# A change to a kernel

A Trainium2 kernel in raw Bass. Each change is traced through the code before it is run; then its result is given, and at the end why.

## The inputs

The reference program's inputs, by name, type and shape:

~~~text
x: float32 [3125, 128]
src: int32 [53125]
dst: int32 [53125]
edge_attr_64: float32 [53125, 64]
edge_weight1: float32 [53125, 1]
L0_gnn_W1: float32 [128, 128]
L0_gnn_a_src1: float32 [4, 32]
L0_gnn_a_dst1: float32 [4, 32]
L0_gnn_b1: float32 [128]
L0_gnn_W2: float32 [128, 128]
L0_gnn_a_src2: float32 [4, 32]
L0_gnn_a_dst2: float32 [4, 32]
L0_gnn_b2: float32 [128]
L1_gnn_W: float32 [128, 128]
L1_gnn_b: float32 [128]
L2_gnn_Wl: float32 [128, 128]
L2_gnn_bl: float32 [128]
L2_gnn_Wr: float32 [128, 128]
L2_gnn_br: float32 [128]
L2_gnn_We: float32 [64, 128]
L2_gnn_att: float32 [4, 32]
L2_gnn_bias_out: float32 [128]
L2_gnn_gn_weight: float32 [128]
L2_gnn_gn_bias: float32 [128]
L2_gnn_gn_mean_scale: float32 [128]
L3_gnn_Wq: float32 [128, 128]
L3_gnn_bq: float32 [128]
L3_gnn_Wk: float32 [128, 128]
L3_gnn_bk: float32 [128]
L3_gnn_Wv: float32 [128, 128]
L3_gnn_bv: float32 [128]
L3_gnn_Wo: float32 [128, 128]
L3_gnn_bo: float32 [128]
~~~

## The kernel

This version passes the check below. Parts that the changes do not touch are left out, as marked.

~~~python
from contextlib import ExitStack
import concourse.bass as bass
from concourse import mybir
ALU = mybir.AluOpType
ACT = mybir.ActivationFunctionType
AX_X = mybir.AxisListType.X
F32 = mybir.dt.float32
I32 = mybir.dt.int32
BF16 = mybir.dt.bfloat16
P = 128
NODES = 3125
EDGES = 53125
D = 128
ED = 64
NP = 125
NI = NODES // NP
GT = 16
TILES = -(-EDGES // (P * GT)) * GT
GROUPS = TILES // GT
QT = 4
# ... lines 21 to 27 left out
NEG = 0.2
# ... lines 29 to 32 left out
VROW = 256
assert NP * NI == NODES and TILES == ACOL // P * GT and GROUPS % 2 == 0 and NCOL + P <= ACOL
GAT1, GAT2, GCN, GATV2, ATTN = range(5)
SOFTMAX = (GAT1, GAT2, GATV2, ATTN)
LN_OF = {GAT1: 0, GCN: 1, GATV2: 2, ATTN: 3}
HEADS = {GAT1: 4, GAT2: 4, GATV2: 4, ATTN: 8}
TF = {GAT1: 136, GAT2: 136, GCN: 128, GATV2: 256, ATTN: 384}
ZR = 27
WP = 12
ROWF = {GAT1: 132, GAT2: 132, GCN: 128, GATV2: 128, ATTN: 256}
WINF = {GAT1: WP, GAT2: WP, GATV2: 128, ATTN: 128}
VOFF = {GAT1: 0, GAT2: 0, GCN: 0, GATV2: 0, ATTN: 128}
C_ID, C_IOTA, C_SAME, C_HM4, C_HM8, C_HX4, C_HX8, C_HZ, C_SZ4, C_SM4, C_SD, C_SZ8, C_DB, C_END = (
# ... lines 46 to 52 stand in the diff
    def at(self, phase, n):
        return sum(self.totals.get(q, 0) for q in range(phase)) + n
def some(n):
    return not isinstance(n, int) or n > 0
class Group:
    def __init__(self, g, par, half):
        self.g, self.par, self.half = g, par, half
class Path:
    def __init__(self, tiles, nodes, added, softmax_adds, gcn_adds):
        self.tiles, self.nodes, self.added = tiles, nodes, added
# ... lines 63 to 73 left out
def build(nc, x_in, src_idx, dst_tile, dst_first, quarter_first, quarter_last, dst_last, dst_last_prev, dst_flat, edge_attr, edge_attr_t,
          edge_weight, weights, w_edge, vectors, bias_rows, consts, out):
    with ExitStack() as ctx:
        def sb(name, shape, dt=F32):
            return ctx.enter_context(nc.sbuf_tensor(name, shape, dt))
        def sem(name):
            return ctx.enter_context(nc.semaphore(name))
# ... lines 81 to 90 left out
        vring = sb("gathered_rows", [P, 2 * GT, VROW])
        oh_mem = sb("one_hot", [P, 3 * GT // 2 * P])
        ohT = sb("one_hot_t", [P, 2, 4 * P])
        tq_sb = sb("edge_features", [P, 2, 4 * P])
        win = sb("window_rows", [P, 8, D])
        ering = sb("edge_attr_ring", [P, 2, GT * ED])
# ... lines 97 to 102 left out
        ident_b = sb("identity", [P, P], BF16)
        s_sb = sb("scores", [P, P])
# ... lines 105 to 136 left out
        cst = sb("constants", [P, C_END])
        wts = sb("weights", [P, 11, D])
        we = sb("w_edge", [ED, D])
        vec = sb("vectors", [P, 13])
        brow = sb("bias_rows", [P, R_END])
# ... lines 142 to 146 left out
        att_col = sb("att_cols", [P, 2, 4])
# ... lines 148 to 155 left out
        oh = oh_mem[:, 0:GT * P].bitcast(BF16).rearrange("p (a b) -> p a b", b=P)
        oh_wide = oh_mem[:, GT * P:3 * GT // 2 * P].rearrange("p (s e) -> p s e", s=2)
        oh_gcn = oh_mem[:, 0:2 * QT * P].rearrange("p (s e) -> p s e", s=2)
        ohT_b = ohT[:, 0, :].bitcast(BF16).rearrange("p (s e) -> p s e", s=2)
        win_b = win[:, :, :].rearrange("p a b -> p (a b)").bitcast(BF16)[:, 0:2 * GT * WP].rearrange(
# ... lines 161 to 163 left out
        kt_sb = ering[:, :, 4 * P:8 * P]
# ... lines 165 to 170 left out
        def temp(par, n, w=1):
            at = (par * 8 + n) * CH
            return vflat[:, at:at + w * CH]
        ident = cst[:, C_ID:C_ID + P]
        tq_flat = tq_sb[:, :, :].rearrange("p s e -> p (s e)")
        end_pen_r = end_pen[:, :].rearrange("p (g e) -> p g e", e=P)[:, :, ::-1]
        psum = [ctx.enter_context(nc.psum_tensor(f"bank{b}", [P, 512], F32)) for b in range(8)]
        b_oht, b_feat, b_keys, b_small, b_sum0, b_sum1, b_e, b_w = psum
        b_sum = (b_sum0, b_sum1)
        p_score, p_chunk = b_small[:, 0:128], b_small[:, 128:256]
# ... lines 181 to 192 stand in the diff
        setup = sem("dve_setup")
        narrow_known = sem("narrow_known")
        drel_made = sem("dst_relative_made")
        waited = sem("waited_apart")
# ... lines 197 to 210 left out
        deg_turned = signal("degree_transposed", {GCN: 1})
        deg_made = signal("degree", {GCN: 2})
        deg_root = signal("degree_root", {GCN: 1})
        idx_copied = signal("src_index_copied", {q: GROUPS for q in ALL})
        rows_in = [[signal(f"rows_gathered{a}{b}", {q: 64 * GROUPS // 2 for q in ALL}) for b in range(4)]
                   for a in range(2)]
        win_in = [signal(f"window_loaded{k}", per_group(16)) for k in range(GT)]
        ea_in = [signal(f"edge_attr_loaded{s}", {GCN: 16 * GROUPS // 2, GATV2: 32 * GROUPS}) for s in range(2)]
        oh_made = signal("one_hot_made", {**per_group(4), GCN: 8 * GROUPS})
# ... lines 220 to 230 stand in the diff
        last_turned = signal("last_max_transposed", per_group(1))
        last_copied = signal("last_max_copied", per_group(1))
        carry_made = signal("carry_made", per_group(1))
        carry_out = signal("carry_shifted_made", per_group(3))
        carry_turned = signal("carry_transposed", per_group(1))
        shift_part = signal("shift_without_next", per_group(1))
        shift_made = signal("shift_made", per_group(1))
        diff_made = signal("diff_made", per_group(2))
# ... lines 239 to 250 left out
        resc_copied = signal("rescale_copied", per_group(2))
# ... lines 252 to 301 left out
        def _(sp):
# ... lines 303 to 315 left out
            sp.dma_start(we[:, :], w_edge[:, :]).then_inc(loaded, 16)
            sp.dma_start(brow[:, :], bias_rows[0:1, :].to_broadcast([P, R_END])).then_inc(loaded, 16)
# ... lines 318 to 327 left out
            def layers(path):
                W, added = path.nodes, path.added
# ... lines 330 to 341 left out
                                sp.dma_start(w, tab[:, s, :, ROWF[q]:TF[q]]).then_inc(tab_stored[s], 16)
                def windows(gr):
                    n = GT // path.tiles
# ... lines 345 to 350 stand in the diff
                    def body(gr, before):
                        starts = windows(gr)
                        if q in (GAT1, GAT2):
                            if some(gr.g * 4 - 4):
# ... lines 355 to 366 stand in the diff
                                if some(gr.g * 16):
                                    sp.wait_ge(win_in[n].sem, win_in[n].at(q, gr.g * 16))
                                sp.dma_start(slot, wtab[q][bass.ds(starts[n], W), :]).then_inc(win_in[n].sem, 16)
                    each_group(sp, body)
                def load_edge_attr(q):
                    def body(gr, before):
                        if some(gr.g * 4 - 4):
                            sp.wait_ge(agg_mm.sem, agg_mm.at(q, gr.g * 4 - 4))
                        v = edge_attr[:, bass.ds(gr.g * (GT * ED), GT * ED)]
                        sp.dma_start(ering[:, gr.par, :], v).then_inc(ea_in[gr.par].sem, 16)
# ... lines 377 to 382 stand in the diff
                        load_edge_attr(q)
                sp.wait_ge(res_added.sem, res_added.at(ATTN, NB))
                sp.dma_start(out.rearrange("(p i) f -> p i f", i=NI), x[0:NP, :, :]).then_inc(out_stored, 16)
# ... lines 386 to 388 left out
            with sp.If(all_narrow > 0):
                layers(NARROW)
# ... lines 391 to 393 left out
        def _(pool):
            pool.wait_ge(loaded, 16 * LOADS)
            def layers(path):
                W, added = path.nodes, path.added
                for q in ALL:
                    pool.wait_ge(tab_stored[0], tab_count(q, TC - 1, 0))
                    pool.wait_ge(tab_stored[1], tab_count(q, TC - 1, 1))
                    def body(gr, before):
                        for b in range(4):
                            if some(gr.half * 64):
                                pool.wait_ge(rows_in[gr.par][b].sem, rows_in[gr.par][b].at(q, gr.half * 64))
                        if some(gr.g):
                            pool.wait_ge(idx_copied.sem, idx_copied.at(q, gr.g))
                        nc.gpsimd.tensor_copy(idx[:, gr.par, :], idx_all[:, bass.ds(gr.g * GT, GT)]).then_inc(
                            idx_copied.sem, 1)
                        pool.wait_ge(idx_copied.sem, idx_copied.at(q, gr.g + 1))
                        for k in range(GT):
                            if k % QT == 0:
                                used = agg_mm if q == GCN else msg_made
                                if some(gr.g * 4 - 8 + k // QT + 1):
                                    pool.wait_ge(used.sem, used.at(q, gr.g * 4 - 8 + k // QT + 1))
                                    pool.sem_inc(waited, 1)
# ... lines 416 to 427 left out
        def _(pe):
            mm, tr = nc.tensor.matmul, nc.tensor.transpose
# ... lines 430 to 437 left out
            def layers(path):
                W, added = path.nodes, path.added
                def turn_hidden(q):
                    for b in range(NB):
# ... lines 442 to 445 left out
                        for j, i in enumerate(batch(b)):
                            last = tr(bank[:, j * NP:(j + 1) * NP], hn[:, i % 8, :], ident[0:NP, 0:NP])
                        last.then_inc(hn_turned.sem, 1)
                def table(q):
# ... lines 450 to 458 left out
                    for i in range(NI):
                        if some(i - 1):
                            pe.wait_ge(tab_made.sem, tab_made.at(q, i - 1))
                        bank = (b_keys, b_e)[i % 2]
                        mm(bank[0:NP, 0:TF[q]], hT[:, i:NODES:NI], rhs, start=True, stop=True).then_inc(tab_mm.sem, 1)
# ... lines 464 to 488 stand in the diff
                            if some(gr.g * 2):
# ... lines 490 to 535 stand in the diff
                            pe.wait_ge(wm_low.sem, wm_low.at(q, gr.g + 1))
                        pe.wait_ge(oh_widened.sem, oh_widened.at(q, gr.g * 4 + u + 1))
                        if some(sums_free(path, u, gr.g, path.softmax_adds)):
                            pe.wait_ge(added.sem, added.at(q, sums_free(path, u, gr.g, path.softmax_adds)))
                        for j in range(QT):
                            mm(sums_of(path, u, j, ZR)[0], msg[:, u % 2, j, :], oh_wide[:, u % 2, j * P:j * P + W],
                               start=j == 0 or path is WIDE, stop=j == QT - 1 or path is WIDE)
                        for j in range(QT):
                            k = QT * u + j
                            last = mm(sums_of(path, u, j, ZR)[1], wm[:, gr.par, k, :], oh[:, gr.par * GT + k, 0:W],
# ... lines 546 to 552 stand in the diff
                        pe.wait_ge(bwd_made.sem, bwd_made.at(q, gr.g + 1))
                        pe.sem_inc(waited, 1)
                        tr(p_last[:, 0:TH], fwd[0:TH, P - 1:P], ident[0:TH, 0:TH])
                        tr(p_first[:, 0:TH], bwd[0:TH, 0:1], ident[0:TH, 0:TH]).then_inc(last_turned.sem, 1)
                    def turn_carry(gr):
                        pe.wait_ge(carry_out.sem, carry_out.at(q, gr.g * 3 + 3))
                        pe.sem_inc(waited, 1)
                        tr(p_carry[0:TH, :], cshift[:, 0:TH], ident[0:1, 0:1])
                        tr(p_own[0:TH, :], rrow[:, 0:TH], ident[0:1, 0:1])
                        tr(p_next[0:TH, :], rnext[:, 0:TH], ident[0:1, 0:1]).then_inc(carry_turned.sem, 1)
                    def turn_weights(gr):
                        if some(gr.g - 1):
                            pe.wait_ge(wm_rest.sem, wm_rest.at(q, gr.g - 1))
                        if some(gr.g * 4 - 4):
                            pe.wait_ge(msg_made.sem, msg_made.at(q, gr.g * 4 - 4))
                            pe.sem_inc(waited, 1)
                        if q != ATTN:
                            pe.wait_ge(mend_made.sem, mend_made.at(q, gr.g + 1))
                            pe.sem_inc(waited, 1)
                            tr(p_wm[gr.par][:, 64:128], mend[0:TH, :], ident[0:TH, 0:TH])
                        pe.wait_ge(wexp_made.sem, wexp_made.at(q, gr.g + 1))
                        pe.sem_inc(waited, 1)
                        tr(p_wm[gr.par][:, 0:TH], wexp[0:TH, 0:P], ident[0:TH, 0:TH]).then_inc(w_turned.sem, 1)
                        hx = C_HX8 if q == ATTN else C_HX4
                        mm(p_resc, cst[0:TH, hx:hx + P], wexp[0:TH, P:P + 1], start=True, stop=True)
# ... lines 578 to 590 stand in the diff
                                aggregate(before, u)
# ... lines 592 to 597 stand in the diff
                        pe.wait_ge(ea_in[gr.par].sem, ea_in[gr.par].at(q, gr.half * 16 + 16))
                        for u in range(4):
                            pe.wait_ge(rows_in[gr.par][u].sem, rows_in[gr.par][u].at(q, gr.half * 64 + 64))
                            pe.wait_ge(oh_made.sem, oh_made.at(q, gr.g * 8 + 2 * u + 2))
                            if some(sums_free(path, u, gr.g, path.gcn_adds)):
                                pe.wait_ge(added.sem, added.at(q, sums_free(path, u, gr.g, path.gcn_adds)))
                            for j in range(QT):
                                mm(sums_of(path, u, j, ED)[0], vring[:, gr.par * GT + QT * u + j, 0:D],
                                   oh_gcn[:, u % 2, j * P:j * P + W],
                                   start=j == 0 or path is WIDE, stop=j == QT - 1 or path is WIDE)
                            for j in range(QT):
                                k = QT * u + j
                                last = mm(sums_of(path, u, j, ED)[1], ering[:, gr.par, ED * k:ED * (k + 1)],
                                          ohT[:, u % 2, j * P:j * P + W],
                                          start=j == 0 or path is WIDE, stop=j == QT - 1 or path is WIDE)
                            last.then_inc(agg_mm.sem, 1)
# ... lines 614 to 616 left out
                def node_products(q):
                    pe.wait_ge(added.sem, added.at(q, path.softmax_adds * GROUPS))
                    for c in range(NCH):
# ... lines 620 to 623 left out
                        if q == GATV2:
                            mm(mb[0:ED, :], cst[0:ZR, C_SD:C_SD + ED], z, start=True, stop=True).then_inc(fin_deg.sem, 1)
# ... lines 626 to 641 left out
                def turn_residual(q):
# ... lines 643 to 650 left out
                    for b in range(NB):
# ... lines 652 to 654 left out
                        for j, i in enumerate(batch(b)):
                            o = bank[0:NP, j * D:(j + 1) * D]
                            if q == ATTN:
                                last = mm(o, acc[:, i:NODES:NI], wt(W_O), start=True, stop=True)
                            else:
                                last = tr(o, acc[:, i:NODES:NI], ident)
                        last.then_inc(res_turned.sem, 1)
                def degrees(q):
                    for i in range(NI):
                        last = tr(b_w[0:NP, 9 * i:9 * i + 9], zacc[0:9, i:NODES:NI], ident[0:9, 0:9])
# ... lines 665 to 695 left out
        def _(act):
            func = nc.scalar.activation
            act.wait_ge(loaded, 16 * LOADS)
            def layers(path):
                W, added = path.nodes, path.added
                def normalize(q):
# ... lines 702 to 704 left out
                    for i in range(NI):
                        if some(i // TB - 1):
                            act.wait_ge(hn_turned.sem, hn_turned.at(q, i // TB - 1))
                        func(hn[:, i % 8, :], x[0:NP, i, :], ACT.Relu, bias=lnv[0:NP, 3, i:i + 1],
                             scale=lnv[0:NP, 2, i:i + 1]).then_inc(hn_made.sem, 1)
                def table(q):
                    for i in range(NI):
# ... lines 712 to 721 left out
                        if q == GCN:
                            func(o, bank[0:NP, 0:TF[q]], ACT.Copy, scale=norm[0:NP, 1, i:i + 1]).then_inc(tab_made.sem, 1)
                        else:
                            func(o, bank[0:NP, 0:TF[q]], ACT.Copy).then_inc(tab_made.sem, 1)
                def softmax_pass(q):
                    H = HEADS[q]
                    TH = H * GT
                    def widen(gr, t):
                        if some(gr.g * 4 + t - 1):
                            act.wait_ge(agg_mm.sem, agg_mm.at(q, gr.g * 4 + t - 1))
                        func(oh_wide[:, t % 2, :].rearrange("p (j n) -> p j n", j=QT)[:, :, 0:W],
                             oh[:, gr.par * GT + 4 * t:gr.par * GT + 4 * t + 4, 0:W], ACT.Copy).then_inc(
                            oh_widened.sem, 1)
# ... lines 735 to 761 stand in the diff
                        act.wait_ge(diff_made.sem, diff_made.at(q, gr.g * 2 + 2))
                        if some(gr.g):
                            act.wait_ge(resc_mm.sem, resc_mm.at(q, gr.g))
                        func(wexp[0:TH, :], diff[0:TH, :], ACT.Exp).then_inc(wexp_made.sem, 1)
                        if before is not None:
                            widen(before, 3)
# ... lines 768 to 770 left out
                        func(wm[:, gr.par, :, 0:8], p_wm[gr.par].rearrange("p (h k) -> p k h", k=GT),
                             ACT.Copy).then_inc(wm_hi.sem, 1)
# ... lines 773 to 776 left out
                        func(resc[:, gr.par, 0:1], p_resc, ACT.Copy).then_inc(resc_copied.sem, 1)
                        func(resc[0:ZR, gr.par, 1:2], p_rescz, ACT.Identity, bias=cst[0:ZR, C_DB:C_DB + 1]).then_inc(resc_copied.sem, 1)
                        act.wait_ge(wm_rest.sem, wm_rest.at(q, gr.g + 1))
                        func(wm[:, gr.par, :, 9:17], wrest[:, :].rearrange("p (h k) -> p k h", k=GT),
                             ACT.Copy).then_inc(wm_mid.sem, 1)
# ... lines 782 to 846 left out
        def _(dve):
# ... lines 848 to 869 left out
            for n, f in ((0, 1.0), (1, -NEG)):
                v.tensor_scalar(att_rep[:, n, :], cst[:, C_SAME:C_SAME + P], vec[:, V_ATT:V_ATT + 1], f,
                                ALU.mult, ALU.mult)
                last = v.tensor_scalar(att_col[:, n, :], cst[:, C_HM4:C_HM4 + 4], vec[:, V_ATT:V_ATT + 1], f,
# ... lines 874 to 900 left out
            for n, w in ((0, W_1), (1, W_2)):
# ... lines 902 to 904 left out
                last = v.tensor_copy(gat_wrep[:, n, :], b_oht[:, 256 * n + 128:256 * n + 256])
            last.then_inc(prepared, 1)
            def layers(path):
                W, added = path.nodes, path.added
                def statistics(q):
                    for i in range(NI):
                        last = v.bn_stats(stat[0:NP, i, :], x[0:NP, i, :])
                    link(last)
                    for i in range(NI):
                        last = v.bn_aggr(mv[0:NP, i, :], stat[0:NP, i, :])
# ... lines 915 to 938 left out
                def split_windows(q):
                    for c in range(TC):
# ... lines 941 to 945 left out
                        part = [wsplit[:, s, :, 4 * n:4 * n + 4] for n in range(3)]
# ... lines 947 to 958 left out
                def windows(gr):
                    n = GT // path.tiles
                    firsts = qfirst if path is NARROW else dfirst
                    dve.load(regs[0:n], firsts[0:1, bass.ds(gr.g * n, n)])
                    return [dve.snap(r, min_val=0, max_val=NODES) for r in regs[0:n]]
# ... lines 964 to 967 left out
                def softmax_pass(q):
                    H = HEADS[q]
                    TH = H * GT
# ... lines 971 to 973 left out
                    def messages(gr, u):
                        rows = vring[:, gr.par * GT + QT * u:gr.par * GT + QT * (u + 1), off:off + D]
                        w = p_wm[gr.par][:, 0:TH].rearrange("p (h k) -> p k h", k=GT)[:, QT * u:QT * (u + 1), :]
                        if q == ATTN:
                            rows = rows.rearrange("e k (d h) -> e k d h", h=H)
                            w = w.unsqueeze(2).to_broadcast([P, QT, D // H, H])
                            o = msg[:, u % 2, :, :].rearrange("e k (d h) -> e k d h", h=H)
                        else:
                            rows = rows.rearrange("e k (h c) -> e k h c", h=H)
# ... lines 983 to 986 left out
                        dve.wait_ge(rows_in[gr.par][u].sem, rows_in[gr.par][u].at(q, gr.half * 64 + 64))
                        if some(gr.g * 4 + u - 1):
                            dve.wait_ge(agg_mm.sem, agg_mm.at(q, gr.g * 4 + u - 1))
                        v.tensor_tensor(o, rows, w, ALU.mult).then_inc(msg_made.sem, 1)
                    def accumulate(gr, u, starts):
                        A, n = path.softmax_adds, QT // path.tiles
                        if u == 0:
                            dve.wait_ge(resc_copied.sem, resc_copied.at(q, gr.g * 2 + 2))
# ... lines 995 to 997 left out
                            v.tensor_tensor(a0, a0, resc[:, gr.par, 0:1], ALU.mult).then_inc(added.sem, 1)
                            v.tensor_tensor(z0, z0, resc[0:ZR, gr.par, 1:2], ALU.mult).then_inc(added.sem, 1)
                        dve.wait_ge(agg_mm.sem, agg_mm.at(q, gr.g * 4 + u + 1))
                        for j in range(n):
                            i = gr.g * A + 2 + 2 * (n * u + j)
                            sa, sz = sums_of(path, u, j, ZR)
                            aw, zw = acc[:, bass.ds(starts[n * u + j], W)], zacc[:, bass.ds(starts[n * u + j], W)]
                            dve.wait_ge(added.sem, added.at(q, i - 1))
# ... lines 1006 to 1017 stand in the diff
                            dve.wait_ge(rows_in[gr.par][3].sem, rows_in[gr.par][3].at(q, gr.half * 64 + 64))
                            for b in range(3):
                                dve.wait_ge(rows_in[gr.par][b].sem, rows_in[gr.par][b].at(q, gr.half * 64 + 64))
                            v.tensor_tensor(hk(s_tmp[:, 0:TH]), p_score[:, 0:TH].rearrange("p (k h) -> p h k", h=H),
                                            vring[:, gr.par * GT:(gr.par + 1) * GT, D:D + 4].rearrange("p k h -> p h k"),
                                            ALU.add).then_inc(score_sum.sem, 1)
                            dve.wait_ge(score_sum.sem, score_sum.at(q, gr.g + 1))
                            if some(gr.g):
                                dve.wait_ge(chunk_in.sem, chunk_in.at(q, gr.g))
                            v.scalar_tensor_tensor(out=s_sb[:, 0:TH], in0=s_tmp[:, 0:TH], scalar=NEG,
                                                   in1=s_tmp[:, 0:TH], op0=ALU.mult, op1=ALU.max).then_inc(
                                score_out.sem, 1)
                    def carry(gr):
                        pen = bass.ds(gr.g * P, P)
                        dve.wait_ge(chunk_in.sem, chunk_in.at(q, gr.g + 1))
                        if some(gr.g):
                            dve.wait_ge(last_turned.sem, last_turned.at(q, gr.g))
                        v.tensor_tensor_scan(fwd[0:TH, :], start_pen[0:TH, pen], p_chunk[0:TH, :], -BIG,
                                             ALU.add, ALU.max).then_inc(fwd_made.sem, 1)
                        dve.wait_ge(fwd_made.sem, fwd_made.at(q, gr.g + 1))
                        v.tensor_tensor_scan(bwd[0:TH, ::-1], end_pen[0:TH, pen], fwd[0:TH, ::-1], -BIG,
                                             ALU.add, ALU.max).then_inc(bwd_made.sem, 1)
                    def row_pens(gr):
                        if some(gr.g):
                            dve.wait_ge(own_made.sem, own_made.at(q, gr.g))
                        v.tensor_copy(row_pen_h[:, 0:H * (GT + 1)].rearrange("p (h k) -> p h k", h=H),
                                      row_pen[:, bass.ds(gr.g, 1), :].to_broadcast([1, H, GT + 1])).then_inc(
                            pens_made.sem, 1)
                        v.tensor_copy(hk(back_pen_h[:, 0:TH]),
                                      back_pen[:, bass.ds(gr.g, 1), :].to_broadcast([1, H, GT])).then_inc(
                            pens_made.sem, 1)
                    def rows(gr):
                        tiles = bass.ds(gr.g * GT, GT)
# ... lines 1051 to 1073 left out
                        v.tensor_tensor(hk(rnext[:, 0:TH])[:, :, 0:GT - 1], hk(rrow[:, 0:TH])[:, :, 1:GT],
                                        cont_pen[:, bass.ds(gr.g * GT + 1, GT - 1)].unsqueeze(1).to_broadcast(
                                            [1, H, GT - 1]), ALU.add).then_inc(carry_out.sem, 1)
                    def weigh(gr):
                        pen = bass.ds(gr.g * P, P)
                        dve.wait_ge(carry_turned.sem, carry_turned.at(q, gr.g + 1))
                        v.scalar_tensor_tensor(out=shift[0:TH, :], in0=first_pen[0:TH, pen], scalar=p_own[0:TH, :],
                                               in1=bwd[0:TH, :], op0=ALU.add, op1=ALU.max).then_inc(shift_part.sem, 1)
                        dve.wait_ge(shift_part.sem, shift_part.at(q, gr.g + 1))
                        v.scalar_tensor_tensor(out=shift[0:TH, :], in0=last_pen[0:TH, pen], scalar=p_next[0:TH, :],
                                               in1=shift[0:TH, :], op0=ALU.add, op1=ALU.max).then_inc(shift_made.sem, 1)
# ... lines 1085 to 1087 left out
                        v.tensor_tensor(diff[0:TH, 0:P], p_chunk[0:TH, :], shift[0:TH, :], ALU.subtract).then_inc(
# ... lines 1089 to 1091 left out
                        if q != ATTN:
                            if some(gr.g):
                                dve.wait_ge(w_turned.sem, w_turned.at(q, gr.g))
                            v.tensor_tensor(mend[0:TH, :], shift[0:TH, :], is_end[0:TH, pen], ALU.mult).then_inc(
# ... lines 1096 to 1103 left out
                                        ALU.subtract).then_inc(wm_rest.sem, 1)
                    def split_low(gr):
                        dve.wait_ge(wm_mid.sem, wm_mid.at(q, gr.g + 1))
                        mid = wm[:, gr.par, :, 9:17]
# ... lines 1108 to 1123 stand in the diff
                            step(gr)
                            if before is not None:
                                accumulate(before, u, starts)
                        split_low(gr)
                    def tail(gr):
                        starts = windows(gr)
# ... lines 1130 to 1135 left out
                    dve.wait_ge(added.sem, added.at(q, path.softmax_adds * GROUPS))
                def gcn_pass(q):
                    def body(gr, before):
                        starts = windows(gr)
                        n = QT // path.tiles
                        def accumulate(u):
                            dve.wait_ge(agg_mm.sem, agg_mm.at(q, gr.g * 4 + u + 1))
                            for j in range(n):
# ... lines 1144 to 1148 left out
                                v.tensor_tensor(aw, aw, sa, ALU.add).then_inc(added.sem, 1)
                                if some(i):
                                    dve.wait_ge(added.sem, added.at(q, i))
                                v.tensor_tensor(ewn, ewn, se, ALU.add).then_inc(added.sem, 1)
# ... lines 1153 to 1232 left out
                def residual(q):
                    for b in range(NB):
# ... lines 1235 to 1240 left out
                        if q == GCN:
                            for j in range(n):
# ... lines 1243 to 1245 left out
                                last = v.scalar_tensor_tensor(out=x[0:NP, i0 + j, :], in0=temp(0, j)[0:NP, 0:D],
                                                              scalar=0.0, in1=x[0:NP, i0 + j, :], op0=ALU.max,
                                                              op1=ALU.add)
                        elif q == ATTN:
# ... lines 1250 to 1254 left out
                            last = v.tensor_tensor(xs, xs, t, ALU.add)
                        else:
                            last = v.tensor_tensor(xs, xs, got, ALU.add)
# ... lines 1258 to 1316 left out
def kernel(**inputs):
# ... lines 1318 to 1320 left out
    arr = {k: np.ascontiguousarray(a) for k, a in inputs.items()}
# ... lines 1322 to 1328 left out
    cst = np.zeros((P, C_END), np.float32)
# ... lines 1330 to 1341 left out
    cst[0:ZR, C_SZ8:C_SZ8 + P] = z == f[None, :] % 8
    cst[0:ZR, C_DB:C_DB + 1] = z == 8
    w = np.concatenate([
        arr["L0_gnn_W1"], arr["L0_gnn_W1"].T, arr["L0_gnn_W2"], arr["L0_gnn_W2"].T, arr["L1_gnn_W"],
        arr["L2_gnn_Wl"], arr["L2_gnn_Wr"], arr["L3_gnn_Wk"].T, arr["L3_gnn_Wv"].T, arr["L3_gnn_Wq"].T,
        arr["L3_gnn_Wo"].T], axis=1)
    vec = np.stack([arr[n].reshape(-1) for n in (
        "L0_gnn_a_src1", "L0_gnn_a_dst1", "L0_gnn_b1", "L0_gnn_a_src2", "L0_gnn_a_dst2", "L0_gnn_b2",
# ... lines 1350 to 1356 stand in the diff
        "dst_tile": dst.reshape(TILES, P).T,
        "dst_first": dst[::P][None, :],
        "quarter_first": dst[::QT * P][None, :],
# ... lines 1360 to 1363 left out
        "edge_attr": attr.reshape(TILES, P, ED).transpose(1, 0, 2).reshape(P, TILES * ED),
# ... lines 1365 to 1378 left out
~~~

## The check

Each version is built for the chip and then run in the instruction-level simulator with its race detector on. The run must end, and the outputs must be finite and agree with the reference within bounds. A version can fail by a data race, a semaphore race, a deadlock, NaN or inf, wrong values, a read of memory that it has not written, or a refusal by the build. The simulator fills memory that was never written with NaN and refuses most reads of bytes that still belong to an earlier tile.

## Change 1, to the kernel above

~~~diff
--- before.py
+++ after.py
@@ -46,7 +46,10 @@
     0, 128, 256, 384, 388, 396, 524, 652, 679, 807, 935, 1063, 1191, 1192)
 (V_AS1, V_AD1, V_B1, V_AS2, V_AD2, V_B2, V_BL, V_BR, V_ATT, V_BO, V_GW, V_GB, V_GM) = range(13)
 (W_1, W_1T, W_2, W_2T, W_G, W_L, W_R, W_K, W_V, W_Q, W_O) = range(11)
-R_G, R_LR, R_KVQ, R_O, R_END = 0, 128, 384, 768, 896
+STEPS = {GATV2: {"add": (1, 3, 7, 11), "leaky": (2, 5, 9, 13), "times": (4, 8, 12, 15), "sum": (6, 10, 14, 16)},
+         ATTN: {"times": (1, 2, 4, 6), "sum": (3, 5, 7, 8)}}
+NSTEP = {GATV2: 16, ATTN: 8}
+R_G, R_LR, R_KVQ, R_O, R_ATT, R_END = 0, 128, 384, 768, 896, 1024
 class Signal:
     def __init__(self, sem, totals):
         self.sem, self.totals = sem, totals
@@ -181,12 +184,19 @@
         p_last, p_first = b_small[0:1, 256:384], b_small[0:1, 384:512]
         p_carry, p_own, p_next = (b_small[:, n:n + 1] for n in range(3))
         p_resc, p_rescz = b_small[:, 8:9], b_small[0:ZR, 9:10]
-        p_oht = b_oht[:, :].bitcast(BF16)[:, 0:4 * P]
+        p_feat = (b_feat, b_keys)
+        p_oht = [[b[:, :].bitcast(BF16)[:, 0:4 * P] for b in (b_oht, b_keys if q in (GAT1, GAT2) else b_oht)] for q in range(5)]
         p_wm = (b_e[:, 0:128], b_w[:, 0:128])
         ALL = range(5)
         per_group = lambda n, phases=SOFTMAX: {q: n * GROUPS for q in phases}
         def signal(name, totals):
             return Signal(sem(name), totals)
+        def turned(path, q, t):
+            if path is NARROW and q == GATV2:
+                return ohT[:, t, :] if t < 2 else ering[:, t - 2, 0:4 * P]
+            return ohT[:, t % 2, :]
+        def turned_before(path, q, t):
+            return t - 3 if path is NARROW and q == GATV2 else t - 1
         NARROW = Path(QT, 64, signal("accumulated_narrow", {**per_group(10), GCN: 8 * GROUPS}), 10, 8)
         WIDE = Path(1, P, signal("accumulated_wide", {**per_group(34), GCN: 32 * GROUPS}), 34, 32)
         loaded = sem("inputs_loaded")
@@ -220,11 +230,10 @@
         oh_turned = signal("one_hot_transposed", per_group(4))
         oh_copied = signal("one_hot_t_copied", per_group(4))
         feat_mm = signal("edge_features_product", per_group(4))
-        feat_act = signal("edge_features_copied", per_group(4, (GATV2, ATTN)))
-        feat_mul = signal("query_times_key", per_group(4, (ATTN,)))
-        score_mm = signal("score_product", per_group(4, (GATV2, ATTN)))
+        score_step = signal("score_steps", {q: NSTEP[q] * GROUPS for q in NSTEP})
+        we_in = sem("w_edge_in_windows")
         score_sum = signal("score_summed", per_group(1, (GAT1, GAT2)))
-        score_out = signal("scores_copied", per_group(1))
+        score_out = signal("scores_copied", per_group(1, (GAT1, GAT2)))
         chunk_in = signal("scores_transposed", per_group(1))
         fwd_made = signal("running_max_made", per_group(1))
         bwd_made = signal("tile_max_made", per_group(1))
@@ -345,6 +354,8 @@
                     firsts = qfirst if path is NARROW else dfirst
                     sp.load(regs[0:n], firsts[0:1, bass.ds(gr.g * n, n)])
                     return [sp.snap(r, min_val=0, max_val=NODES) for r in regs[0:n]]
+                def load_w_edge():
+                    sp.dma_start(win[W:, :, :], w_edge.unsqueeze(1).to_broadcast([ED, 8, D])).then_inc(we_in, 16)
                 def load_windows(q):
                     sp.wait_ge(tab_stored[0], tab_count(q, TC - 1, 0))
                     sp.wait_ge(tab_stored[1], tab_count(q, TC - 1, 1))
@@ -355,12 +366,13 @@
                                 sp.wait_ge(feat_mm.sem, feat_mm.at(q, gr.g * 4 - 4))
                         for t in range(4):
                             if q in (GATV2, ATTN):
-                                if some(gr.g * 4 + t - 1):
-                                    sp.wait_ge(feat_mm.sem, feat_mm.at(q, gr.g * 4 + t - 1))
+                                if some(gr.g * 4 + turned_before(path, q, t)):
+                                    sp.wait_ge(feat_mm.sem, feat_mm.at(q, gr.g * 4 + turned_before(path, q, t)))
                             if q == GATV2:
                                 e0 = gr.g * (GT * P) + t * 4 * P
-                                sp.dma_start(ering[0:ED, t % 2, 0:4 * P],
-                                             edge_attr_t[:, bass.ds(e0, 4 * P)]).then_inc(ea_in[t % 2].sem, 16)
+                                place = turned(path, q, t)[W:, :] if path is NARROW else ering[0:ED, t % 2, 0:4 * P]
+                                sp.dma_start(place, edge_attr_t[:, bass.ds(e0, 4 * P)]).then_inc(
+                                    ea_in[t % 2].sem, 16)
                             for n in range(QT // path.tiles * t, QT // path.tiles * (t + 1)):
                                 slot = (win_b[:W, gr.par * GT + n, :] if q in (GAT1, GAT2) else
                                         win[:W, gr.par * 4 + n if path is NARROW else n % 8, :])
@@ -377,6 +389,8 @@
                     each_group(sp, body)
                 for q in ALL:
                     store_tables(q)
+                    if q == GATV2 and path is NARROW:
+                        load_w_edge()
                     if q in WINF:
                         load_windows(q)
                     else:
@@ -464,25 +478,23 @@
                 def softmax_pass(q):
                     H = HEADS[q]
                     TH = H * GT
+                    banks_t = 2 if q in (GAT1, GAT2) else 1
                     def turn_one_hot(gr, t):
                         pe.wait_ge(oh_made.sem, oh_made.at(q, gr.g * 4 + t + 1))
-                        if some(gr.g * 4 + t):
-                            pe.wait_ge(oh_copied.sem, oh_copied.at(q, gr.g * 4 + t))
+                        if some(gr.g * 4 + t - banks_t + 1):
+                            pe.wait_ge(oh_copied.sem, oh_copied.at(q, gr.g * 4 + t - banks_t + 1))
                         pe.sem_inc(waited, 1)
                         for j in range(4):
-                            last = tr(p_oht[0:W, j * P:(j + 1) * P], oh[:, gr.par * GT + 4 * t + j, 0:W], ident_b[:, :])
+                            last = tr(p_oht[q][t % 2][0:W, j * P:(j + 1) * P], oh[:, gr.par * GT + 4 * t + j, 0:W], ident_b[:, :])
                         last.then_inc(oh_turned.sem, 1)
                     def edge_features(gr, t):
                         pe.wait_ge(oh_copied.sem, oh_copied.at(q, gr.g * 4 + t + 1))
-                        if q in (GATV2, ATTN):
-                            pe.wait_ge(rows_in[gr.par][t].sem, rows_in[gr.par][t].at(q, gr.half * 64 + 64))
                         if q == GATV2:
                             pe.wait_ge(ea_in[t % 2].sem, ea_in[t % 2].at(q, gr.g * 32 + 16 * (t // 2) + 16))
-                            if some(gr.g * 4 + t):
-                                pe.wait_ge(feat_act.sem, feat_act.at(q, gr.g * 4 + t))
-                        if q == ATTN:
-                            if some(gr.g * 4 + t):
-                                pe.wait_ge(feat_mul.sem, feat_mul.at(q, gr.g * 4 + t))
+                        if q in (GATV2, ATTN):
+                            read = STEPS[q]["add" if q == GATV2 else "times"][t - 2] - (NSTEP[q] if t < 2 else 0)
+                            if some(gr.g * NSTEP[q] + read):
+                                pe.wait_ge(score_step.sem, score_step.at(q, gr.g * NSTEP[q] + read))
                         if q in (GAT1, GAT2) and t == 0:
                             if some(gr.g):
                                 pe.wait_ge(score_sum.sem, score_sum.at(q, gr.g))
@@ -490,46 +502,25 @@
                                 pe.wait_ge(resc_copied.sem, resc_copied.at(q, gr.g * 2))
                         for j in range(4):
                             k = 4 * t + j
-                            rows = vring[:, gr.par * GT + k, 0:D]
                             n = k // path.tiles
                             if k % path.tiles == 0:
                                 pe.wait_ge(win_in[n].sem, win_in[n].at(q, gr.g * 16 + 16))
-                            w = (win_b[:W, gr.par * GT + n, :] if q in (GAT1, GAT2) else
-                                 win[:W, gr.par * 4 + n if path is NARROW else n % 8, :])
-                            o = ohT[:W, t % 2, j * P:(j + 1) * P]
-                            f = b_feat[:, j * P:(j + 1) * P]
+                            e = slice(j * P, (j + 1) * P)
+                            slot = gr.par * 4 + n if path is NARROW else n % 8
+                            f = p_feat[t % 2][:, e]
                             if q in (GAT1, GAT2):
-                                o = ohT_b[:W, t % 2, j * P:(j + 1) * P]
                                 for part in range(3):
-                                    last = mm(p_score[:, 4 * k:4 * k + 4], o, w[:, 4 * part:4 * part + 4],
+                                    last = mm(p_score[:, 4 * k:4 * k + 4], ohT_b[:W, t % 2, e],
+                                              win_b[:W, gr.par * GT + n, 4 * part:4 * part + 4],
                                               start=part == 0, stop=part == 2)
                             elif q == GATV2:
-                                mm(f, rows, ident, start=True, stop=False)
-                                mm(f, w, o, start=False, stop=False)
-                                last = mm(f, we[:, :], ering[0:ED, t % 2, j * P:(j + 1) * P], start=False, stop=True)
+                                last = mm(f, turned(path, q, t)[:, e], win[:, slot, :], start=True,
+                                          stop=path is NARROW)
+                                if path is WIDE:
+                                    last = mm(f, ering[0:ED, t % 2, e], we[:, :], start=False, stop=True)
                             else:
-                                tr(b_keys[:, j * P:(j + 1) * P], rows, ident)
-                                last = mm(f, w, o, start=True, stop=True)
+                                last = mm(f, turned(path, q, t)[:W, e], win[:W, slot, :], start=True, stop=True)
                         last.then_inc(feat_mm.sem, 1)
-                    def scores(gr, t):
-                        if q == GATV2:
-                            pe.wait_ge(feat_act.sem, feat_act.at(q, gr.g * 4 + t + 1))
-                        else:
-                            pe.wait_ge(feat_mul.sem, feat_mul.at(q, gr.g * 4 + t + 1))
-                        if t == 0:
-                            if some(gr.g):
-                                pe.wait_ge(score_out.sem, score_out.at(q, gr.g))
-                            if some(gr.g * 2):
-                                pe.wait_ge(resc_copied.sem, resc_copied.at(q, gr.g * 2))
-                        for j in range(4):
-                            k = 4 * t + j
-                            o, e = p_score[:, H * k:H * k + H], slice(j * P, (j + 1) * P)
-                            if q == GATV2:
-                                mm(o, tq_sb[:, t % 2, e], att_col[:, 0, :], start=True, stop=False)
-                                last = mm(o, kt_sb[:, t % 2, e], att_col[:, 1, :], start=False, stop=True)
-                            else:
-                                last = mm(o, tq_sb[:, t % 2, e], cst[:, C_HM8:C_HM8 + 8], start=True, stop=True)
-                        last.then_inc(score_mm.sem, 1)
                     def aggregate(gr, u):
                         pe.wait_ge(msg_made.sem, msg_made.at(q, gr.g * 4 + u + 1))
                         if u == 0:
@@ -546,7 +537,10 @@
                                       start=j == 0 or path is WIDE, stop=j == QT - 1 or path is WIDE)
                         last.then_inc(agg_mm.sem, 1)
                     def turn_scores(gr):
-                        pe.wait_ge(score_out.sem, score_out.at(q, gr.g + 1))
+                        if q in (GAT1, GAT2):
+                            pe.wait_ge(score_out.sem, score_out.at(q, gr.g + 1))
+                        else:
+                            pe.wait_ge(score_step.sem, score_step.at(q, (gr.g + 1) * NSTEP[q]))
                         pe.sem_inc(waited, 1)
                         tr(p_chunk[0:TH, :], s_sb[:, 0:TH], ident).then_inc(chunk_in.sem, 1)
                     def turn_ends(gr):
@@ -578,13 +572,11 @@
                         mm(p_rescz, cst[0:TH, C_HZ:C_HZ + ZR], wexp[0:TH, P:P + 1], start=True,
                            stop=True).then_inc(resc_mm.sem, 1)
                     def body(gr, before):
+                        turn_one_hot(gr, 0)
                         for t in range(4):
-                            turn_one_hot(gr, t)
+                            if t < 3:
+                                turn_one_hot(gr, t + 1)
                             edge_features(gr, t)
-                            if t > 0 and q in (GATV2, ATTN):
-                                scores(gr, t - 1)
-                        if q in (GATV2, ATTN):
-                            scores(gr, 3)
                         for u, step in enumerate((turn_scores, turn_ends, turn_carry, turn_weights)):
                             step(gr)
                             if before is not None:
@@ -592,6 +584,8 @@
                     def tail(gr):
                         for u in range(4):
                             aggregate(gr, u)
+                    if q == GATV2 and path is NARROW:
+                        pe.wait_ge(we_in, 16)
                     each_group(pe, body, tail)
                 def gcn_pass(q):
                     def body(gr, before):
@@ -735,27 +729,10 @@
                     def body(gr, before):
                         for t in range(4):
                             act.wait_ge(oh_turned.sem, oh_turned.at(q, gr.g * 4 + t + 1))
-                            if some(gr.g * 4 + t - 1):
-                                act.wait_ge(feat_mm.sem, feat_mm.at(q, gr.g * 4 + t - 1))
-                            func(ohT_b[:W, t % 2, :] if q in (GAT1, GAT2) else ohT[:W, t % 2, :], p_oht[:W, :], ACT.Copy).then_inc(oh_copied.sem, 1)
-                            if q == GATV2:
-                                act.wait_ge(feat_mm.sem, feat_mm.at(q, gr.g * 4 + t + 1))
-                                if some(gr.g * 4 + t - 1):
-                                    act.wait_ge(score_mm.sem, score_mm.at(q, gr.g * 4 + t - 1))
-                                func(tq_sb[:, t % 2, :], b_feat[:, :], ACT.Relu)
-                                func(kt_sb[:, t % 2, :], b_feat[:, :], ACT.Relu, scale=-1.0).then_inc(feat_act.sem, 1)
-                            if q == ATTN:
-                                act.wait_ge(feat_mm.sem, feat_mm.at(q, gr.g * 4 + t + 1))
-                                if some(gr.g * 4 + t - 1):
-                                    act.wait_ge(feat_mul.sem, feat_mul.at(q, gr.g * 4 + t - 1))
-                                func(kt_sb[:, t % 2, :], b_keys[:, :], ACT.Copy).then_inc(feat_act.sem, 1)
-                        if q in (GATV2, ATTN):
-                            act.wait_ge(score_mm.sem, score_mm.at(q, gr.g * 4 + 4))
-                            if some(gr.g):
-                                act.wait_ge(chunk_in.sem, chunk_in.at(q, gr.g))
-                            func(s_sb[:, 0:TH].rearrange("p (h k) -> p h k", k=GT),
-                                 p_score[:, 0:TH].rearrange("p (k h) -> p h k", h=H), ACT.Copy,
-                                 scale=0.25 if q == ATTN else 1.0).then_inc(score_out.sem, 1)
+                            if some(gr.g * 4 + turned_before(path, q, t)):
+                                act.wait_ge(feat_mm.sem, feat_mm.at(q, gr.g * 4 + turned_before(path, q, t)))
+                            func(ohT_b[:W, t % 2, :] if q in (GAT1, GAT2) else turned(path, q, t)[:W, :],
+                                 p_oht[q][t % 2][:W, :], ACT.Copy).then_inc(oh_copied.sem, 1)
                         if before is not None:
                             for t in range(3):
                                 widen(before, t)
@@ -1006,12 +983,40 @@
                             v.tensor_tensor(aw, aw, sa, ALU.add).then_inc(added.sem, 1)
                             dve.wait_ge(added.sem, added.at(q, i))
                             v.tensor_tensor(zw, zw, sz, ALU.add).then_inc(added.sem, 1)
-                    def query_times_key(gr, t):
-                        dve.wait_ge(feat_act.sem, feat_act.at(q, gr.g * 4 + t + 1))
-                        if some(gr.g * 4 + t - 1):
-                            dve.wait_ge(score_mm.sem, score_mm.at(q, gr.g * 4 + t - 1))
-                        v.tensor_tensor(tq_sb[:, t % 2, :], kt_sb[:, t % 2, :], b_feat[:, :], ALU.mult).then_inc(
-                            feat_mul.sem, 1)
+                    def edge_scores(gr, t, step):
+                        base, at = gr.g * NSTEP[q], STEPS[q]
+                        f, act_f = tq_sb[:, t % 2, :], kt_sb[:, t % 2, :]
+                        tiles = lambda ap: ap.rearrange("e (k f) -> e k f", f=D)
+                        keys = vring[:, gr.par * GT + QT * t:gr.par * GT + QT * (t + 1), 0:D]
+                        if step == ("add" if q == GATV2 else "times"):
+                            dve.wait_ge(feat_mm.sem, feat_mm.at(q, gr.g * 4 + t + 1))
+                            dve.wait_ge(rows_in[gr.par][t].sem, rows_in[gr.par][t].at(q, gr.half * 64 + 64))
+                            if t > 1:
+                                dve.wait_ge(score_step.sem, score_step.at(q, base + at["sum"][t - 2]))
+                        if step == "add":
+                            last = v.tensor_tensor(tiles(f), tiles(p_feat[t % 2][:, :]), keys, ALU.add)
+                        elif step == "leaky":
+                            dve.wait_ge(score_step.sem, score_step.at(q, base + at["add"][t]))
+                            last = v.scalar_tensor_tensor(out=act_f, in0=f, scalar=NEG, in1=f, op0=ALU.mult,
+                                                          op1=ALU.max)
+                        elif step == "times" and q == GATV2:
+                            dve.wait_ge(score_step.sem, score_step.at(q, base + at["leaky"][t]))
+                            last = v.tensor_tensor(tiles(f), tiles(act_f), brow[:, R_ATT:R_ATT + D].unsqueeze(
+                                1).to_broadcast([P, QT, D]), ALU.mult)
+                        elif step == "times":
+                            last = v.scalar_tensor_tensor(out=tiles(f), in0=tiles(p_feat[t % 2][:, :]), scalar=0.25,
+                                                          in1=keys, op0=ALU.mult, op1=ALU.mult)
+                        else:
+                            dve.wait_ge(score_step.sem, score_step.at(q, base + at["times"][t]))
+                            if t == 0:
+                                if some(gr.g):
+                                    dve.wait_ge(chunk_in.sem, chunk_in.at(q, gr.g))
+                            parts = (tiles(f).rearrange("e k (h c) -> e k h c", h=H) if q == GATV2 else
+                                     tiles(f).rearrange("e k (d h) -> e k h d", h=H))
+                            last = v.tensor_reduce(
+                                s_sb[:, 0:TH].rearrange("p (h k) -> p k h", k=GT)[:, QT * t:QT * (t + 1), :],
+                                parts, AX_X, ALU.add)
+                        last.then_inc(score_step.sem, 1)
                     def scores(gr):
                         if q in (GAT1, GAT2):
                             dve.wait_ge(feat_mm.sem, feat_mm.at(q, gr.g * 4 + 4))
@@ -1108,16 +1113,29 @@
                         v.tensor_tensor(wm[:, gr.par, :, 18:26], wrest[:, :].rearrange("p (h k) -> p k h", k=GT),
                                         mid, ALU.subtract).then_inc(wm_low.sem, 1)
                     def body(gr, before):
-                        starts = windows(before) if before is not None else None
-                        row_pens(gr)
                         for t in range(4):
                             one_hots(gr, t, oh[:, gr.par * GT + QT * t:gr.par * GT + QT * (t + 1), 0:W]).then_inc(
                                 oh_made.sem, 1)
-                            if q == ATTN and t > 0:
-                                query_times_key(gr, t - 1)
-                        if q == ATTN:
-                            query_times_key(gr, 3)
-                        scores(gr)
+                        row_pens(gr)
+                        starts = windows(before) if before is not None else None
+                        if q in (GAT1, GAT2):
+                            scores(gr)
+                        elif q == GATV2:
+                            for t in range(5):
+                                if t < 4:
+                                    edge_scores(gr, t, "add")
+                                if t > 0:
+                                    edge_scores(gr, t - 1, "times")
+                                if t < 4:
+                                    edge_scores(gr, t, "leaky")
+                                if t > 0:
+                                    edge_scores(gr, t - 1, "sum")
+                        else:
+                            for t in range(5):
+                                if t < 4:
+                                    edge_scores(gr, t, "times")
+                                if t > 0:
+                                    edge_scores(gr, t - 1, "sum")
                         for u, step in enumerate((carry, rows, weigh, split_rest)):
                             if before is not None:
                                 messages(before, u)
@@ -1350,7 +1368,8 @@
         "L2_gnn_bl", "L2_gnn_br", "L2_gnn_att", "L2_gnn_bias_out", "L2_gnn_gn_weight", "L2_gnn_gn_bias",
         "L2_gnn_gn_mean_scale")], axis=1)
     rows = np.concatenate([arr[n] for n in (
-        "L1_gnn_b", "L2_gnn_bl", "L2_gnn_br", "L3_gnn_bk", "L3_gnn_bv", "L3_gnn_bq", "L3_gnn_bo")])[None, :]
+        "L1_gnn_b", "L2_gnn_bl", "L2_gnn_br", "L3_gnn_bk", "L3_gnn_bv", "L3_gnn_bq", "L3_gnn_bo")]
+                          + [arr["L2_gnn_att"].reshape(-1)])[None, :]
     data = {
         "x": arr["x"],
         "src_idx": src.reshape(TILES, P).T,
~~~

### Trace

1. The diff, hunk by hunk.
 - Constants: STEPS, NSTEP, R_ATT; `brow` grows to 1024 columns.
 - Views: `p_feat` (b_feat, b_keys); `p_oht[q][t % 2]` with b_keys for GAT; `turned`, with four buffers on NARROW GATV2 (ohT 0, 1; ering 0, 1); `turned_before`.
 - Signals: `score_step` and `we_in` replace feat_act, feat_mul and score_mm.
 - SP: `load_w_edge` into `win[W:]`; the edge-attribute DMA goes to `turned(...)[W:]`, with new reuse waits.
 - PE: one-hot turning runs one quarter ahead; features come out as [edges, D]; `scores` is removed; `turn_scores` waits on `score_step`; PE waits `we_in`.
 - ACT: feature and score copies are removed.
 - DVE: `edge_scores` and a new body order.
 - Host: the attention vector joins `rows`.

2. Do the STEPS numbers match the issue order? GATV2 issues add0=1, leaky0=2; add1=3, times0=4, leaky1=5, sum0=6; add2=7, times1=8, leaky2=9, sum1=10; add3=11, times2=12, leaky3=13, sum2=14; times3=15, sum3=16. All match. ATTN gives times 1, 2, 4, 6 and sum 3, 5, 7, 8, matching too. The group totals 16 and 8 agree with NSTEP.

3. Is a feature bank overwritten while DVE reads it? PE's `read` at t=0 is `add[-2] - 16` = 7-16 = -9, so at g=1 it waits for 7, which is add2 of group 0, the last reader of b_feat. At t=1 it is 11-16 = -5, which is add3. At t=2 it is add0 = 1. For ATTN, t=0 gives 4-8 = -4, which is times2. The bank reuse closes.

4. Are the new DVE operands legal and written? `add` takes one PSUM and one SBUF input; `times` of ATTN likewise. `leaky` reads f twice at the same start partition. `act_f` is ering columns 512:1024, disjoint from the 0:512 that `turned` uses. `brow[:, R_ATT:R_ATT + D]` is columns 896:1024; the host row has 128 + 256 + 384 + 128 = 896 columns before it, so the broadcast load fills it. `add` at t=2 waits sum0 before f and act_f are reused. Across groups, `carry` waits chunk_in, which follows a PE wait on all 16 steps. These close.

5. Does the stacked matmul read written rows? On NARROW, W=64. `turned[:, e]` has one-hot in rows 0:64 from ACT and edge attributes in 64:128 from SP. `win[:, slot, :]` has the window in 0:64 and w_edge in 64:128 for all eight slots. PE waits `we_in` 16, `win_in[n]`, oh_copied and ea_in. K=128 and N=128 are legal. Readiness rests on each wait really naming its own DMA.

6. Is buffer reuse safe with four buffers? `turned_before` returns t-3. At g=1, t=0 the wait is feat_mm >= 1, so group 0 quarter 0 has been read; at t=3 it is 4. Data reuse is guarded by the right count. At g=0 the values are -3, -2, -1, 0, so `some` emits no wait.

7. Does each increment of `ea_in[t % 2]` remain tied to one DMA? There are still two semaphores, while four buffers now hold loads. Before the change, SP waited feat_mm >= g*4+t-1 before quarter t. For t=2 that is feat_mm >= g*4+1, which PE raises only after it has passed the ea_in wait of quarter 0. So at most one DMA per semaphore was outstanding.

8. Run it now at g=0 on NARROW. SP issues t=0: DMA to ohT[64:, 0], +16 on ea_in[0], then the window DMA on win_in[0]. t=1 goes to ea_in[1]. t=2 has turned_before = -1, so no wait: its DMA into ering[64:, 0, 0:512] also adds 16 to ea_in[0]. No line between them waits on ea_in[0] or on feat_mm. t=3 repeats this on ea_in[1]. PE's first wait is `ea_in[0] >= 0*32 + 16*0 + 16 = 16`.

9. Can both loads supply that 16? The Trainium skill's DMA page states that each participating engine posts its own +1, that completion is not FIFO per issuing engine, and that two in-flight DMAs sharing a semaphore can fill each other's count, so that a wait passes before the first has landed. Thus 10 increments from t=0 and 6 from t=2 meet the wait, with part of ohT[64:, 0] stale.

10. Does any other wait separate them? The window DMAs wait on `win_in[n]` at g*16, and only their own semaphore; at g=0 there is no wait. In a middle group, g=1, t=0 waits feat_mm >= 1, though ea_in[0] for group 0's t=2 (value 32) may be outstanding. t=2 at g=1 waits feat_mm >= 3, which says nothing of group 1's t=0 (value 48). The last group has the same pattern. The window loads carry an explicit `sp.wait_ge(win_in[n].sem, ...)` before reissue; the ea_in loads have none. The suspicion stands.

11. Is the NARROW path taken? It is under `sp.If(all_narrow > 0)`. 53125 edges over 3125 nodes are 17 per node, so a 512-edge quarter spans about 30 nodes, under 64 if degrees are even; the deciding computation is left out. In WIDE the old t-1 wait remains and the semaphore is clean.

12. Removed `resc_copied` wait for GATV2 and ATTN: `turn_scores` writes p_chunk in b_small, where ACT reads p_resc of the previous group. DVE's `split_low` of the previous group waits wm_mid, which ACT issues after the resc copies; ScalarE is strict FIFO per the skill, and score_step follows on DVE. This closes by that chain.

13. b_keys in GAT: table i=24 uses b_keys, and at g=0 `turn_one_hot(gr, 1)` waits only oh_made, since 0+1-2+1 = 0. Whether oh_made implies ACT's copy of i=24 depends on the left-out `split_windows` and setup lines, so this possible bank conflict stays undecided.

14. Deadlock: PE turns t+1 before features t. For t+1=1 with one bank it waits oh_copied 1, and ACT's copy of quarter 0 needs only oh_turned. At ATTN, ACT's t=2 copy needs feat_mm 1, which is already issued. No cycle appears.

15. Weighing: step counts, banks and operands close. The shared ea_in semaphores follow from printed lines and are exposed in the very first NARROW GATV2 group; the b_keys question precedes it but rests on unseen lines. The forecast is a semaphore race on ea_in.

Verdict before the run: it fails with a semaphore race (chance of passing: 8 in 100).

### Result

The version failed with a semaphore race.

~~~text
SemaphoreRace: PE (I-8311) waits for semaphore $150 edge_attr_loaded0 >= 224, which can be met by SP (I-549) (incremented it to 224) and also by SP (I-561) (incremented it to 240): on hardware the wait may pass after either.
~~~

## Trying a fix

Steps 7 to 9 found this fault. The 26 groups give GCN a total of 208, so PE's >= 224 is quarter 0 of group 0. SP (I-549) raises to 224 and SP (I-561), quarter 2, to 240. Each load needs the preceding one on its semaphore landed, as the windows already wait on `win_in[n]`.

~~~diff
--- before.py
+++ after.py
@@ -370,4 +370,6 @@
                                     sp.wait_ge(feat_mm.sem, feat_mm.at(q, gr.g * 4 + turned_before(path, q, t)))
                             if q == GATV2:
+                                if some(gr.g * 32 + 16 * (t // 2)):
+                                    sp.wait_ge(ea_in[t % 2].sem, ea_in[t % 2].at(q, gr.g * 32 + 16 * (t // 2)))
                                 e0 = gr.g * (GT * P) + t * 4 * P
                                 place = turned(path, q, t)[W:, :] if path is NARROW else ering[0:ED, t % 2, 0:4 * P]
~~~

Before quarter t, SP waits for exactly the increments of all earlier loads on that semaphore, so the next load is ordered after those that PE's wait counts. The four buffers and `turned_before` stay. SP waits only for loads it has already issued, so no cycle arises, and no semaphore is added. The remaining risk is a second fault hidden in the WIDE path or ATTN, or in the removed `resc_copied` wait; the printed orderings seem to cover these. Chance of passing: 83 in 100.

The patched version passed the check.

The run confirms that the race is gone; the patched version was not run on a chip. It cures the fault but adds more order than the four buffers need. The try's "Each load needs the preceding one on its semaphore landed" is stricter than the rule: a load ordered after PE's wait for the preceding one is safe too, and with a semaphore for each of the four buffers the `turned_before` wait would give that order. A quarter's load no longer starts before the load two quarters earlier has landed, and the window loads behind it on SP are held too. On the wide path the wait repeats what the `t - 1` wait gives. No other printed load needs mending.

## Why change 1 failed

The rule comes from the message and the Trainium skill's DMA page: a waited count must not be reachable with the help of a later DMA's increments while the counted DMA is still in flight. A later increment is safe once it is ordered after that wait, or after the increments that the wait counts.

In the starting kernel the wait for `feat_mm` at `gr.g * 4 + t - 1` gave the first order, because PE raises that count only after its own `ea_in` wait two quarters earlier. The patched version gives the second.

On a chip, increments of the later DMA can fill the count that PE's `ea_in` wait names while the earlier data is still partly stale.

The trace in hindsight. The trace's forecast was right. Step 7 found what had kept one load outstanding per semaphore, and steps 8 and 9 decided it.

Step 8's "0*32 + 16*0 + 16 = 16" is only the phase-relative count: `.at` adds GCN's 208. Step 10's 32 and 48 are likewise relative and stand for 240 and 256. The finding is unaffected.

Step 11 leaned on left-out lines for the narrow path; the result supports it, since the wide path keeps the `t - 1` wait. Step 13 stayed open on left-out lines; the patched version has the same b_keys use, and the check reported nothing there, which settles nothing for the chip.

To carry over. When a change gives DMA loads more buffers and loosens the reuse wait, check whether that wait was also what kept a single DMA in flight per semaphore, and count the semaphores against the new depth.
